# Limiting how many embedding gathers the GpSimd queue keeps outstanding

A Trainium2 kernel in raw Bass, reviewed for correctness before it was run.

## The reference

~~~python
import numpy as np
import jax
import jax.numpy as jnp
def _softmax(x, axis=-1):
    return jax.nn.softmax(x, axis=axis)
def _gelu(x):
    return jax.nn.gelu(x, approximate=True)
def _silu(x):
    return jax.nn.silu(x)
def _sigmoid(x):
    return jax.nn.sigmoid(x)
def _layernorm(x, axis=-1, eps=1e-05):
    m = jnp.mean(x, axis=axis, keepdims=True)
    v = jnp.var(x, axis=axis, keepdims=True)
    return (x - m) / jnp.sqrt(v + eps)
def _scatter_add(tgt, idx, src, axis=0):
    return tgt.at[idx].add(src)
def _segment_sum(src, seg, n):
    return jax.ops.segment_sum(src, seg, n)
kernel_name = 'mk_dlrm_tower_d1_rec_r8_107fd1'
def setup_inputs(seed: int=0):
    np.random.seed(seed)
    _w = jnp.asarray
    def _rec_inputs():
        import jax
        import jax.numpy as jnp
        _tk = jax.random.key(seed)
        dense_ctx = jax.random.normal(jax.random.fold_in(_tk, 190), (2048, 16), jnp.float32)
        ids = jnp.stack([jax.random.randint(jax.random.fold_in(_tk, 200 + f), (2048,), 0, v, jnp.int32) for f, v in enumerate([125000, 1250, 1000, 1000, 1000, 1000, 1250, 1250, 1250, 1000, 1000, 1250, 1000, 125000, 12500, 1250, 1250, 12500, 125000, 1000, 1250, 1000, 12500, 12500, 1250, 1250, 1000, 1250, 1250, 1250, 1250, 1250, 12500, 1250, 1000, 1250, 1000, 12500, 12500])], axis=1)
        tbl_0 = 0.05 * jax.random.normal(jax.random.fold_in(_tk, 500 + 0), (125000, 64), jnp.float32)
        tbl_1 = 0.05 * jax.random.normal(jax.random.fold_in(_tk, 500 + 1), (1250, 64), jnp.float32)
        tbl_2 = 0.05 * jax.random.normal(jax.random.fold_in(_tk, 500 + 2), (1000, 64), jnp.float32)
        tbl_3 = 0.05 * jax.random.normal(jax.random.fold_in(_tk, 500 + 3), (1000, 64), jnp.float32)
        tbl_4 = 0.05 * jax.random.normal(jax.random.fold_in(_tk, 500 + 4), (1000, 64), jnp.float32)
        tbl_5 = 0.05 * jax.random.normal(jax.random.fold_in(_tk, 500 + 5), (1000, 64), jnp.float32)
        tbl_6 = 0.05 * jax.random.normal(jax.random.fold_in(_tk, 500 + 6), (1250, 64), jnp.float32)
        tbl_7 = 0.05 * jax.random.normal(jax.random.fold_in(_tk, 500 + 7), (1250, 64), jnp.float32)
        tbl_8 = 0.05 * jax.random.normal(jax.random.fold_in(_tk, 500 + 8), (1250, 64), jnp.float32)
        tbl_9 = 0.05 * jax.random.normal(jax.random.fold_in(_tk, 500 + 9), (1000, 64), jnp.float32)
        tbl_10 = 0.05 * jax.random.normal(jax.random.fold_in(_tk, 500 + 10), (1000, 64), jnp.float32)
        tbl_11 = 0.05 * jax.random.normal(jax.random.fold_in(_tk, 500 + 11), (1250, 64), jnp.float32)
        tbl_12 = 0.05 * jax.random.normal(jax.random.fold_in(_tk, 500 + 12), (1000, 64), jnp.float32)
        tbl_13 = 0.05 * jax.random.normal(jax.random.fold_in(_tk, 500 + 13), (125000, 64), jnp.float32)
        tbl_14 = 0.05 * jax.random.normal(jax.random.fold_in(_tk, 500 + 14), (12500, 64), jnp.float32)
        tbl_15 = 0.05 * jax.random.normal(jax.random.fold_in(_tk, 500 + 15), (1250, 64), jnp.float32)
        tbl_16 = 0.05 * jax.random.normal(jax.random.fold_in(_tk, 500 + 16), (1250, 64), jnp.float32)
        tbl_17 = 0.05 * jax.random.normal(jax.random.fold_in(_tk, 500 + 17), (12500, 64), jnp.float32)
        tbl_18 = 0.05 * jax.random.normal(jax.random.fold_in(_tk, 500 + 18), (125000, 64), jnp.float32)
        tbl_19 = 0.05 * jax.random.normal(jax.random.fold_in(_tk, 500 + 19), (1000, 64), jnp.float32)
        tbl_20 = 0.05 * jax.random.normal(jax.random.fold_in(_tk, 500 + 20), (1250, 64), jnp.float32)
        tbl_21 = 0.05 * jax.random.normal(jax.random.fold_in(_tk, 500 + 21), (1000, 64), jnp.float32)
        tbl_22 = 0.05 * jax.random.normal(jax.random.fold_in(_tk, 500 + 22), (12500, 64), jnp.float32)
        tbl_23 = 0.05 * jax.random.normal(jax.random.fold_in(_tk, 500 + 23), (12500, 64), jnp.float32)
        tbl_24 = 0.05 * jax.random.normal(jax.random.fold_in(_tk, 500 + 24), (1250, 64), jnp.float32)
        tbl_25 = 0.05 * jax.random.normal(jax.random.fold_in(_tk, 500 + 25), (1250, 64), jnp.float32)
        tbl_26 = 0.05 * jax.random.normal(jax.random.fold_in(_tk, 500 + 26), (1000, 64), jnp.float32)
        tbl_27 = 0.05 * jax.random.normal(jax.random.fold_in(_tk, 500 + 27), (1250, 64), jnp.float32)
        tbl_28 = 0.05 * jax.random.normal(jax.random.fold_in(_tk, 500 + 28), (1250, 64), jnp.float32)
        tbl_29 = 0.05 * jax.random.normal(jax.random.fold_in(_tk, 500 + 29), (1250, 64), jnp.float32)
        tbl_30 = 0.05 * jax.random.normal(jax.random.fold_in(_tk, 500 + 30), (1250, 64), jnp.float32)
        tbl_31 = 0.05 * jax.random.normal(jax.random.fold_in(_tk, 500 + 31), (1250, 64), jnp.float32)
        tbl_32 = 0.05 * jax.random.normal(jax.random.fold_in(_tk, 500 + 32), (12500, 64), jnp.float32)
        tbl_33 = 0.05 * jax.random.normal(jax.random.fold_in(_tk, 500 + 33), (1250, 64), jnp.float32)
        tbl_34 = 0.05 * jax.random.normal(jax.random.fold_in(_tk, 500 + 34), (1000, 64), jnp.float32)
        tbl_35 = 0.05 * jax.random.normal(jax.random.fold_in(_tk, 500 + 35), (1250, 64), jnp.float32)
        tbl_36 = 0.05 * jax.random.normal(jax.random.fold_in(_tk, 500 + 36), (1000, 64), jnp.float32)
        tbl_37 = 0.05 * jax.random.normal(jax.random.fold_in(_tk, 500 + 37), (12500, 64), jnp.float32)
        tbl_38 = 0.05 * jax.random.normal(jax.random.fold_in(_tk, 500 + 38), (12500, 64), jnp.float32)
        _rk = jax.random.fold_in(_tk, 7)
        W_top1 = 0.0833333 * jax.random.normal(jax.random.fold_in(_tk, 801), (144, 512), jnp.float32)
        W_top2 = 0.0441942 * jax.random.normal(jax.random.fold_in(_tk, 802), (512, 256), jnp.float32)
        W_top3 = 0.0625 * jax.random.normal(jax.random.fold_in(_tk, 803), (256, 1), jnp.float32)
        b_top1 = jnp.zeros((512,), jnp.float32)
        b_top2 = jnp.zeros((256,), jnp.float32)
        return (dense_ctx, ids, tbl_0, tbl_1, tbl_2, tbl_3, tbl_4, tbl_5, tbl_6, tbl_7, tbl_8, tbl_9, tbl_10, tbl_11, tbl_12, tbl_13, tbl_14, tbl_15, tbl_16, tbl_17, tbl_18, tbl_19, tbl_20, tbl_21, tbl_22, tbl_23, tbl_24, tbl_25, tbl_26, tbl_27, tbl_28, tbl_29, tbl_30, tbl_31, tbl_32, tbl_33, tbl_34, tbl_35, tbl_36, tbl_37, tbl_38, W_top1, b_top1, W_top2, b_top2, W_top3)
    dense_ctx, ids, tbl_0, tbl_1, tbl_2, tbl_3, tbl_4, tbl_5, tbl_6, tbl_7, tbl_8, tbl_9, tbl_10, tbl_11, tbl_12, tbl_13, tbl_14, tbl_15, tbl_16, tbl_17, tbl_18, tbl_19, tbl_20, tbl_21, tbl_22, tbl_23, tbl_24, tbl_25, tbl_26, tbl_27, tbl_28, tbl_29, tbl_30, tbl_31, tbl_32, tbl_33, tbl_34, tbl_35, tbl_36, tbl_37, tbl_38, W_top1, b_top1, W_top2, b_top2, W_top3 = _rec_inputs()
    def _L0_rec_setup():
        import jax, jax.numpy as jnp
        import numpy as np
        B, F, E, UNITS = (1024, 39, 64, 128)
        key = jax.random.key(seed)
        k1, k2 = jax.random.split(key)
        embeds = jax.random.normal(k1, (B, F, E), dtype=jnp.float32)
        inner_w = jax.random.normal(k2, (UNITS, F), dtype=jnp.float32) * (2.0 / (UNITS + F)) ** 0.5
        return {'embeds': embeds, 'inner_w': inner_w}
    _L0_rec_all = _L0_rec_setup()
    _L0_rec_in = {k: v for k, v in _L0_rec_all.items() if k in ('inner_w',)}
    del _L0_rec_all
    return {'dense_ctx': dense_ctx, 'ids': ids, 'tbl_0': tbl_0, 'tbl_1': tbl_1, 'tbl_2': tbl_2, 'tbl_3': tbl_3, 'tbl_4': tbl_4, 'tbl_5': tbl_5, 'tbl_6': tbl_6, 'tbl_7': tbl_7, 'tbl_8': tbl_8, 'tbl_9': tbl_9, 'tbl_10': tbl_10, 'tbl_11': tbl_11, 'tbl_12': tbl_12, 'tbl_13': tbl_13, 'tbl_14': tbl_14, 'tbl_15': tbl_15, 'tbl_16': tbl_16, 'tbl_17': tbl_17, 'tbl_18': tbl_18, 'tbl_19': tbl_19, 'tbl_20': tbl_20, 'tbl_21': tbl_21, 'tbl_22': tbl_22, 'tbl_23': tbl_23, 'tbl_24': tbl_24, 'tbl_25': tbl_25, 'tbl_26': tbl_26, 'tbl_27': tbl_27, 'tbl_28': tbl_28, 'tbl_29': tbl_29, 'tbl_30': tbl_30, 'tbl_31': tbl_31, 'tbl_32': tbl_32, 'tbl_33': tbl_33, 'tbl_34': tbl_34, 'tbl_35': tbl_35, 'tbl_36': tbl_36, 'tbl_37': tbl_37, 'tbl_38': tbl_38, 'W_top1': W_top1, 'b_top1': b_top1, 'W_top2': W_top2, 'b_top2': b_top2, 'W_top3': W_top3, 'L0_rec_inner_w': _L0_rec_in['inner_w']}
def reference(dense_ctx, ids, tbl_0, tbl_1, tbl_2, tbl_3, tbl_4, tbl_5, tbl_6, tbl_7, tbl_8, tbl_9, tbl_10, tbl_11, tbl_12, tbl_13, tbl_14, tbl_15, tbl_16, tbl_17, tbl_18, tbl_19, tbl_20, tbl_21, tbl_22, tbl_23, tbl_24, tbl_25, tbl_26, tbl_27, tbl_28, tbl_29, tbl_30, tbl_31, tbl_32, tbl_33, tbl_34, tbl_35, tbl_36, tbl_37, tbl_38, W_top1, b_top1, W_top2, b_top2, W_top3, L0_rec_inner_w):
    import jax
    import jax.numpy as jnp
    def _L0_rec_ref(embeds, inner_w):
        import jax, jax.numpy as jnp
        import numpy as np
        B, F, E, UNITS = (1024, 39, 64, 128)
        delta = jnp.einsum('uf,bfe->bue', inner_w, embeds)
        lp = jnp.sum(delta * delta, axis=-1)
        return lp
    e = jnp.stack([tbl_0[ids[:, 0]], tbl_1[ids[:, 1]], tbl_2[ids[:, 2]], tbl_3[ids[:, 3]], tbl_4[ids[:, 4]], tbl_5[ids[:, 5]], tbl_6[ids[:, 6]], tbl_7[ids[:, 7]], tbl_8[ids[:, 8]], tbl_9[ids[:, 9]], tbl_10[ids[:, 10]], tbl_11[ids[:, 11]], tbl_12[ids[:, 12]], tbl_13[ids[:, 13]], tbl_14[ids[:, 14]], tbl_15[ids[:, 15]], tbl_16[ids[:, 16]], tbl_17[ids[:, 17]], tbl_18[ids[:, 18]], tbl_19[ids[:, 19]], tbl_20[ids[:, 20]], tbl_21[ids[:, 21]], tbl_22[ids[:, 22]], tbl_23[ids[:, 23]], tbl_24[ids[:, 24]], tbl_25[ids[:, 25]], tbl_26[ids[:, 26]], tbl_27[ids[:, 27]], tbl_28[ids[:, 28]], tbl_29[ids[:, 29]], tbl_30[ids[:, 30]], tbl_31[ids[:, 31]], tbl_32[ids[:, 32]], tbl_33[ids[:, 33]], tbl_34[ids[:, 34]], tbl_35[ids[:, 35]], tbl_36[ids[:, 36]], tbl_37[ids[:, 37]], tbl_38[ids[:, 38]]], axis=1)
    z = _L0_rec_ref(e, L0_rec_inner_w)
    z = z.reshape(z.shape[0], -1)
    h = jnp.concatenate([z, dense_ctx], axis=1)
    h = jnp.maximum(h @ W_top1 + b_top1, 0.0)
    h = jnp.maximum(h @ W_top2 + b_top2, 0.0)
    y = h @ W_top3
    return y
_drawn_inputs = setup_inputs
def setup_inputs(seed=0):
    import zlib
    import numpy as np
    out = dict(_drawn_inputs(seed))
    spreads = {'b_top1': (0.0, 0.344), 'b_top2': (0.0, 0.1)}
    factors = {'tbl_0': 7.667,
     'tbl_1': 6.316,
     'tbl_2': 7.191,
     'tbl_3': 8.0,
     'tbl_4': 6.245,
     'tbl_5': 7.473,
     'tbl_6': 6.799,
     'tbl_7': 6.71,
     'tbl_8': 6.822,
     'tbl_9': 7.213,
     'tbl_10': 6.627,
     'tbl_11': 7.554,
     'tbl_12': 7.503,
     'tbl_13': 8.0,
     'tbl_14': 7.05,
     'tbl_15': 6.046,
     'tbl_16': 6.225,
     'tbl_17': 7.23,
     'tbl_18': 6.545,
     'tbl_19': 8.0,
     'tbl_20': 6.564,
     'tbl_21': 7.459,
     'tbl_22': 6.405,
     'tbl_23': 6.855,
     'tbl_24': 6.506,
     'tbl_25': 7.432,
     'tbl_26': 6.481,
     'tbl_27': 5.987,
     'tbl_28': 7.94,
     'tbl_29': 6.66,
     'tbl_30': 8.0,
     'tbl_31': 6.829,
     'tbl_32': 7.129,
     'tbl_33': 6.942,
     'tbl_34': 6.631,
     'tbl_35': 7.569,
     'tbl_36': 6.833,
     'tbl_37': 7.87,
     'tbl_38': 7.973}
    for name, (base, spread) in spreads.items():
        noise = np.random.default_rng([zlib.crc32(name.encode()), seed]).standard_normal(out[name].shape)
        drawn = base * np.exp(spread * noise) if base else spread * noise
        out[name] = jnp.asarray(drawn.astype(out[name].dtype))
    for name, factor in factors.items():
        out[name] = (out[name] * factor).astype(out[name].dtype)
    return out
~~~

## The kernel before

This version passed the check below.

~~~python
from contextlib import ExitStack
import concourse.bass as bass
import numpy as np
from concourse import mybir
F32 = mybir.dt.float32
BF16 = mybir.dt.bfloat16
F16 = mybir.dt.float16
F32R = mybir.dt.float32r
I32 = mybir.dt.int32
ALU = mybir.AluOpType
ACT = mybir.ActivationFunctionType
AX = mybir.AxisListType
P = 128
B, F, E, U = 2048, 39, 64, 128
D, H1, H2 = 16, 512, 256
TB = 128
NB = 2 * TB
STEPS = B // NB
KP = 125
WIDE = (slice(0, 112), slice(112, KP))
PAIR_CH = [8] * 6 + [10] * 3
PAIRS = len(PAIR_CH)
N_ONEHOT = 2 * PAIRS
PARTS = 3
GROUPS = [(0, 1), (2, 3), (4, 5), (6, 7), (8,)]
NG = len(GROUPS)
GROUP_OF = {k: g for g, pairs in enumerate(GROUPS) for k in pairs}
IDS_PARTS = (slice(0, 12), slice(12, N_ONEHOT))
IDS_LAST_GROUP = (2, NG - 1)
GATHERS = F - N_ONEHOT
J = 3
EG = 22
PITCH = J * EG
KT = J * F
UG = 4
UNITS = 6
WIDTH = [min(UG, EG - UG * u) for u in range(UNITS)]
ROWS_J = [J] * (UNITS - 1) + [2]
QUADS = 16
XS = 3
STACKED_BY = [3 * 16] * UNITS
STACKED_IN = [sum(STACKED_BY[k::XS]) for k in range(XS)]
SQUARES = QUADS // 2
SUMS = QUADS // 4
L = 2 * QUADS
START = -6.5
JOBS = [("look", (n // 2, n % 2), -3.9 + 1.5 * n) for n in range(2 * PAIRS)]
JOBS += [("mlp", part, at) for part, at in enumerate((22.3, 23, 23.8, 24.6))]
assert len(JOBS) % 2 == 0
UNIT_AT = [QUADS * h + 3 * u for h in range(2) for u in range(UNITS)]
TURN_AT = [at - 6 for at in UNIT_AT]
HIGH_LAG = 0.3
STACK_HIGH_LAG = 0.5
STACK_TOP_LAG = 0.9
LOW_LAG = 0.5
STACK_LOW_LAG = 0.8
JOB_LAG = 0.4
FILL_LAG = 0.6
READ_LAG = -0.2
HOT_AT = [(-9.5, -8.5), (-0.5, 0.7), (4, 5), (9.5, 10.5), (15.5, 16.5)]
IDS_AT = (6, 17.5)
LOOKS = 2 * PAIRS
MLP_READS = [2, 4, 6, 7]
MLPS = MLP_READS[-1]
def mlp_jobs(s):
    for n, (kind, part, at) in enumerate(JOBS):
        if kind == "mlp":
            yield n, at - 20 if isinstance(s, int) and s == STEPS - 1 else at
def timetable(rows, s):
    steps = [(at + k * L, k, name, n) for k in (-1, 0, 1) for at, name, n in rows(s + k)
             if START <= at + k * L < START + L]
    return [step[1:] for step in sorted(steps, key=lambda step: step[0])]
def build(nc, tables, ids, ids_by_field, ids16, dense_t, w_t, w1, b1, w2, b2, w3, out):
    with ExitStack() as ctx:
        def sb(name, shape, dt):
            return ctx.enter_context(nc.sbuf_tensor(name, shape, dt))
        def pb(name, shape, dt):
            return ctx.enter_context(nc.psum_tensor(name, shape, dt))
        def sem(name):
            return ctx.enter_context(nc.semaphore(name))
        x_all = sb("x_all", [P, 4, F * PITCH], F32)
        x = [x_all[:, k, :] for k in range(4)]
        x_slots = [t.rearrange("p (f c) -> p f c", c=PITCH) for t in x]
        sq_all = sb("sq_all", [P, 2, TB * 16], F32)
        sq = [sq_all[:, k, :].rearrange("p (b e) -> p b e", e=16) for k in range(2)]
        in_x = x_all[0:KP, 2:4, :].rearrange("p k c -> p (k c)")
        in_sq = sq_all[0:KP, :, :].rearrange("p k c -> p (k c)")
        STAGE = 2 * 10 * E
        homes = [in_x[:, k * STAGE:] for k in range(4)] + [in_sq[:, k * STAGE:] for k in range(3)]
        home_of = [0, 1, 2, 3, 4, 5, 6, 4, 5]
        stage = [homes[home_of[k]][:, 0:2 * ch * E].rearrange("p (q c e) -> p q c e", q=2, c=ch)
                 for k, ch in enumerate(PAIR_CH)]
        idx = [sb(f"idx{k}", [P, F], I32) for k in range(4)]
        idh = sb("idh", [KP, N_ONEHOT, NB], F16)
        onehot = [sb("onehot0", [KP, 8 * 4 * NB], BF16), sb("onehot1", [KP, 10 * 4 * NB], BF16)]
        hot_of = [onehot[g % 2][:, 0:PAIR_CH[pairs[0]] * 2 * len(pairs) * NB]
                  .rearrange("p (c q b) -> p c q b", c=PAIR_CH[pairs[0]], b=NB) for g, pairs in enumerate(GROUPS)]
        table = [sb(f"table{k}", [KP, 2, ch, PARTS, E], BF16) for k, ch in enumerate(PAIR_CH)]
        row_no = {ch: sb(f"row_no{ch}", [KP, ch], F32) for ch in sorted(set(PAIR_CH))}
        xh = [sb(f"xh{k}", [KT, TB * UG], F32R) for k in range(2)]
        xl = [sb(f"xl{k}", [KT, TB * UG], F32R) for k in range(2)]
        xs = [sb(f"xs{k}", [KT, J, TB * UG], F32R) for k in range(XS)]
        ws_f = sb("ws_f", [KT, U], F32)
        ws = sb("ws", [KT, U], F32R)
        ident = sb("ident", [P, P], F32)
        ones = sb("ones", [P, P], F32)
        zp = sb("zp", [P, TB, SUMS], F32)
        z = [sb(f"z{k}", [P, NB], F32) for k in range(2)]
        dense_f = sb("dense_f", [P, NB], F32)
        dense = sb("dense", [P, NB], F32R)
        y = sb("y", [1, NB], F32)
        w1z = sb("w1z", [P, H1], F32)
        w1d = sb("w1d", [P, H1], F32R)
        w2s = sb("w2s", [P, H1 // P, H2], F32)
        w3s = sb("w3s", [P, H2 // P], F32)
        b1s = sb("b1s", [P, H1 // P], F32)
        b2s = sb("b2s", [P, H2 // P], F32)
        h1 = sb("h1", [P, H1 // P, NB], F32)
        w1d_f = h1[:, 0:2, :].rearrange("p k c -> p (k c)")
        h2 = sb("h2", [P, H2 // P, NB], F32)
        ids_f = onehot[1][0:N_ONEHOT, 0:2 * B].bitcast(I32)
        ids_h = h1[0:N_ONEHOT, :, :].rearrange("p k c -> p (k c)").bitcast(F16)
        delta = [pb(f"delta{k}", [P, 2, TB, UG], F32) for k in range(2)]
        turned = [pb(f"turned{k}", [P, TB * UG], F32) for k in range(2)]
        side = [pb(f"side{k}", [P, 512], F32) for k in range(2)]
        idx_in = [sem(f"idx_in{k}") for k in range(4)]
        gathered = [sem(f"gathered{k}") for k in range(4)]
        ids_raw_in = sem("ids_raw_in")
        ids_half = sem("ids_half")
        ids16_out = sem("ids16_out")
        ids_in = [sem(f"ids_in{part}") for part in range(2)]
        tables_in = [sem(f"tables_in{k}") for k in range(PAIRS)]
        ws_in = sem("ws_in")
        w1d_in = sem("w1d_in")
        dense_in = sem("dense_in")
        rest_in = sem("rest_in")
        bias_in = sem("bias_in")
        stored = sem("stored")
        pads_zero = sem("pads_zero")
        ones_set = sem("ones_set")
        dense_zero = sem("dense_zero")
        w1d_zero = sem("w1d_zero")
        ident_set = sem("ident_set")
        rows_set = sem("rows_set")
        part1 = sem("part1")
        rest1 = sem("rest1")
        part2 = sem("part2")
        split = sem("split")
        hot = sem("hot")
        looked = sem("looked")
        filled = sem("filled")
        turned_up = sem("turned_up")
        xh_ready = sem("xh_ready")
        xl_ready = sem("xl_ready")
        stacked = [sem(f"stacked{k}") for k in range(XS)]
        dense_high = sem("dense_high")
        dense_low = sem("dense_low")
        w_high = sem("w_high")
        w_low = sem("w_low")
        projected = sem("projected")
        squared = sem("squared")
        summed = sem("summed")
        z_ready = sem("z_ready")
        mlp_done = sem("mlp_done")
        mlp_read = sem("mlp_read")
        out_row = out.rearrange("b o -> o b")
        at_units = lambda s: s * 2 * UNITS
        at_quads = lambda s: s * 2 * QUADS
        at_looks = lambda s: (s + 1) * LOOKS
        at_groups = lambda s: (s + 1) * NG
        at_mlps = lambda s: (s - 1) * 4
        at_reads = lambda s: (s - 1) * MLPS
        def in_range(s, first=0, last=STEPS - 1):
            return not isinstance(s, int) or first <= s <= last
        def wait(eng, semaphore, value):
            if not isinstance(value, int) or value > 0:
                eng.wait_ge(semaphore, value)
        def wait_stacked(eng, s, h, u):
            if u < 0:
                u += UNITS
                h -= 1
            if isinstance(s, int) and 2 * s + h < 0:
                return
            eng.wait_ge(stacked[u % XS], (s * 2 + h) * STACKED_IN[u % XS] + sum(STACKED_BY[u % XS:u + 1:XS]))
        def wait_projected(eng, s, h, u):
            if u < 0:
                u += UNITS
                h -= 1
            if isinstance(s, int) and 2 * s + h < 0:
                return
            eng.wait_ge(projected, at_quads(s) + QUADS * h + min(3 * u + 3, QUADS))
        def supersteps(eng, step, first, last):
            assert (last - first) % 2 == 1
            with eng.Fori(0, (last - first + 1) // 2) as i:
                for k in range(2):
                    step(i * 2 + (first + k), (first + k) % 2)
        with nc.Block() as block:
            @block.sync
            def _(sp):
                def load_idx(s, k):
                    sp.dma_start(idx[k][:, :], ids[bass.ds((s * 2 + k % 2) * TB, TB), :]).then_inc(idx_in[k], 16)
                def load_ids(s, part):
                    fields = IDS_PARTS[part]
                    src = ids16[bass.ds(s, 1), fields, :].rearrange("s f b -> (s f b)")
                    for rows in WIDE:
                        sp.dma_start(idh[rows, fields, :].rearrange("p f b -> p (f b)"),
                                     src.partition_broadcast(rows.stop - rows.start)).then_inc(ids_in[part], 16)
                def load_dense(s):
                    for i in range(4):
                        sp.dma_start(dense_f[32 * i:32 * i + D, :], dense_t[:, bass.ds((s - 1) * NB, NB)]).then_inc(dense_in, 16)
                def stack_high(s, h, u):
                    sp.wait_ge(xh_ready, at_units(s) + UNITS * h + u + 1)
                    sp.nop(nofuse=True)
                    wait_projected(sp, s, h, u - XS)
                    w = TB * WIDTH[u]
                    sp.dma_start(xs[u % XS][F:2 * F, :, 0:w].bitcast(F32),
                                 xh[u % 2][:, 0:w].bitcast(F32)).then_inc(stacked[u % XS], 16)
                def stack_low(s, h, u):
                    sp.wait_ge(xl_ready, at_units(s) + UNITS * h + u + 1)
                    w = TB * WIDTH[u]
                    sp.dma_start(xs[u % XS][2 * F:3 * F, :, 0:w].bitcast(F32),
                                 xl[u % 2][:, 0:w].bitcast(F32)).then_inc(stacked[u % XS], 16)
                load_idx(0, 0)
                load_idx(0, 1)
                for k, ch in enumerate(PAIR_CH):
                    if k >= 7:
                        sp.wait_ge(split, k - 3 + 1)
                    for q in range(2):
                        for rows in WIDE:
                            sp.dma_start(stage[k][rows, q, :, :], tables[2 * k + q].rearrange("(p c) e -> p c e", c=ch)[rows, :, :]).then_inc(tables_in[k], 16)
                    if k == 3:
                        for i in range(3):
                            sp.dma_start(ws_f[F * i:F * i + F, :], w_t).then_inc(ws_in, 16)
                load_idx(1, 2)
                load_idx(1, 3)
                sp.wait_ge(hot, 3)
                load_ids(1, 0)
                sp.wait_ge(w1d_zero, 1)
                for i in range(4):
                    sp.dma_start(w1d_f[32 * i:32 * i + D, :], w1[P:P + D, :]).then_inc(w1d_in, 16)
                sp.wait_ge(hot, NG)
                load_ids(1, 1)
                sp.dma_start(w1z[:, :], w1[0:P, :]).then_inc(rest_in, 16)
                sp.dma_start(w2s[:, :, :], w2.rearrange("(k p) n -> p k n", p=P)).then_inc(rest_in, 16)
                with nc.allow_non_contiguous_dma(reason="small vectors, once"):
                    sp.dma_start(w3s[:, :], w3.rearrange("(k p) o -> p (k o)", p=P)).then_inc(rest_in, 16)
                    sp.dma_start(b1s[:, :], b1.rearrange("(k p) -> p k", p=P)).then_inc(bias_in, 16)
                    sp.dma_start(b2s[:, :], b2.rearrange("(k p) -> p k", p=P)).then_inc(bias_in, 16)
                def rows(s):
                    todo = []
                    if in_range(s):
                        todo += [(at + STACK_HIGH_LAG, "stack high", U) for U, at in enumerate(TURN_AT)]
                        todo += [(at + STACK_LOW_LAG, "stack low", U) for U, at in enumerate(TURN_AT)]
                    if in_range(s, last=STEPS - 3):
                        todo += [(QUADS * h - 5, "idx", h) for h in range(2)]
                        todo += [(IDS_AT[part], "ids", part) for part in range(2)]
                    if in_range(s, first=1, last=STEPS):
                        todo += [(-6.4, "dense", 0)]
                    return todo
                def step(s, p):
                    for k, name, n in timetable(rows, s):
                        if name == "stack high":
                            stack_high(s + k, n // UNITS, n % UNITS)
                        elif name == "stack low":
                            stack_low(s + k, n // UNITS, n % UNITS)
                        elif name == "idx":
                            slot = 2 * ((p + k) % 2) + n
                            sp.wait_ge(gathered[slot], (s + k - (p + k) % 2 + 2) * (8 * GATHERS))
                            sp.nop(nofuse=True)
                            load_idx(s + k + 2, slot)
                        elif name == "ids":
                            sp.wait_ge(hot, at_groups(s + k) + IDS_LAST_GROUP[n] + 1)
                            sp.nop(nofuse=True)
                            load_ids(s + k + 2, n)
                        else:
                            wait(sp, dense_low, s + k - 1)
                            sp.nop(nofuse=True)
                            load_dense(s + k)
                sp.wait_ge(dense_zero, 1)
                step(0, 0)
                step(1, 1)
                supersteps(sp, step, 2, STEPS - 3)
                step(STEPS - 2, 0)
                step(STEPS - 1, 1)
                step(STEPS, 0)
                sp.wait_ge(stored, 16 * STEPS)
            @block.gpsimd
            def _(pool):
                def gather(s, p, first=False):
                    for h in range(2):
                        k = 2 * p + h
                        if not first:
                            pool.wait_ge(turned_up, at_units(s - 2) + UNITS * (h + 1))
                        pool.wait_ge(idx_in[k], 16 if first else s * 8 + (16 - 8 * p))
                        if not first:
                            pool.nop(nofuse=True)
                        for f in range(N_ONEHOT, F):
                            pool.indirect_dma_start(
                                x_slots[k][:, f, 0:E], None, tables[f],
                                bass.IndirectOffsetOnAxis(idx[k][:, f:f + 1], 0),
                            ).then_inc(gathered[k], 16)
                for ch, rows in row_no.items():
                    pool.iota(rows[:, :], [[1, ch]], base=0, channel_multiplier=ch,
                              allow_small_or_imprecise_dtypes=True).then_inc(rows_set, 1)
                pool.wait_ge(ones_set, 1)
                pool.affine_select(ident[:, :], ones[:, :], [[-1, P]], ALU.is_equal, 0.0,
                                   base=0, channel_multiplier=1).then_inc(ident_set, 1)
                gather(0, 0, first=True)
                pool.wait_ge(split, 4)
                pool.wait_ge(ids16_out, 16)
                gather(1, 1, first=True)
                supersteps(pool, gather, 2, STEPS - 1)
            @block.tensor
            def _(pe):
                def free_bank(s, n):
                    known = isinstance(s, int)
                    for back in range(3):
                        for m in reversed(range(n if back == 0 else len(JOBS))):
                            kind, what = JOBS[m][:2]
                            there = not known or (s - back >= 1 if kind == "mlp" else -1 <= s - back < STEPS - 1)
                            if m % 2 == n % 2 and there:
                                if kind == "look":
                                    pe.wait_ge(filled, at_looks(s - back) + 2 * what[0] + what[1] + 1)
                                else:
                                    pe.wait_ge(mlp_read, at_reads(s - back) + MLP_READS[what])
                                return
                def look_up(s, n, k, h):
                    free_bank(s, n)
                    g = GROUP_OF[k]
                    if h == 0:
                        pe.wait_ge(hot, at_groups(s) + g + 1)
                    if isinstance(s, int) and s == -1 and h == 0:
                        pe.wait_ge(split, k + 1)
                    for q in range(2):
                        for c in range(PAIR_CH[k]):
                            mm = pe.matmul(side[n % 2][:, q * PARTS * E:(q + 1) * PARTS * E],
                                           hot_of[g][:, c, 2 * (k - GROUPS[g][0]) + q, h * TB:(h + 1) * TB],
                                           table[k][:, q, c, :, :].rearrange("p r e -> p (r e)"),
                                           start=c == 0, stop=c == PAIR_CH[k] - 1)
                    mm.then_inc(looked, 1)
                def mlp(s, n, part, p):
                    if part == 0:
                        pe.wait_ge(z_ready, 2 * s)
                        pe.wait_ge(dense_low, s)
                    free_bank(s, n)
                    bank = side[n % 2]
                    if part < 2:
                        for m in range(2):
                            cols = slice((2 * part + m) * P, (2 * part + m + 1) * P)
                            o = bank[:, m * NB:(m + 1) * NB]
                            pe.matmul(o, w1z[:, cols], z[1 - p][:, :], start=True, stop=False)
                            mm = pe.matmul(o, w1d[:, cols], dense[:, :], start=False, stop=True)
                    elif part == 2:
                        for m in range(2):
                            for k in range(H1 // P):
                                if m == 0:
                                    pe.wait_ge(mlp_read, at_reads(s) + k + 1)
                                mm = pe.matmul(bank[:, m * NB:(m + 1) * NB], w2s[:, k, m * P:(m + 1) * P],
                                               h1[:, k, :], start=k == 0, stop=k == H1 // P - 1)
                    else:
                        for k in range(H2 // P):
                            pe.wait_ge(mlp_read, at_reads(s) + MLP_READS[1] + k + 1)
                            mm = pe.matmul(bank[0:1, 0:NB], w3s[:, k:k + 1], h2[:, k, :],
                                           start=k == 0, stop=k == H2 // P - 1)
                    mm.then_inc(mlp_done, 1)
                def transpose(s, h, u, p):
                    k = 2 * p + h
                    if u == 0:
                        pe.wait_ge(gathered[k], (s - p + 2) * (8 * GATHERS))
                        pe.wait_ge(filled, at_looks(s) + h - 1)
                    wait(pe, xl_ready, at_units(s) + UNITS * h + u - 1)
                    o = turned[u % 2][0:KT, 0:TB * WIDTH[u]].rearrange("p (b g) -> p b g", g=WIDTH[u])
                    for g in range(WIDTH[u]):
                        e0 = UG * u + g
                        mm = pe.transpose(o[:, :, g], x[k][:, e0:e0 + EG * (KT - 1) + 1:EG], ident[:, :])
                    mm.then_inc(turned_up, 1)
                def project(s, h, n):
                    u = min(n // 3, UNITS - 1)
                    if n % 3 == 0:
                        wait_stacked(pe, s, h, u)
                    if n % 2 == 0:
                        wait(pe, squared, (s * 2 + h) * SQUARES + n // 2 - 1)
                    o = delta[n // 2 % 2][:, n % 2, :, :]
                    if n < QUADS - 1:
                        mm = pe.matmul(o.rearrange("p b g -> p (b g)"), ws[:, :], xs[u % XS][:, n % 3, :], start=True, stop=True)
                    else:
                        for j in range(2):
                            mm = pe.matmul(o[:, :, 2 * j:2 * j + 2], ws[:, :],
                                           xs[u % XS][:, j, 0:2 * TB].rearrange("p (b g) -> p b g", g=2), start=True, stop=True)
                    mm.then_inc(projected, 1)
                def rows(s):
                    todo = []
                    if in_range(s):
                        todo += [(at, "transpose", U) for U, at in enumerate(TURN_AT)]
                        todo += [(n, "project", n) for n in range(2 * QUADS)]
                    if in_range(s, last=STEPS - 2):
                        todo += [(at + JOB_LAG, "look up", n) for n, (kind, _, at) in enumerate(JOBS) if kind == "look"]
                    if in_range(s, first=1, last=STEPS):
                        todo += [(at + JOB_LAG, "mlp", n) for n, at in mlp_jobs(s)]
                    return todo
                def step(s, p):
                    for k, name, n in timetable(rows, s):
                        if name == "transpose":
                            transpose(s + k, n // UNITS, n % UNITS, (p + k) % 2)
                        elif name == "project":
                            project(s + k, n // QUADS, n % QUADS)
                        elif name == "look up":
                            look_up(s + k, n, *JOBS[n][1])
                        else:
                            mlp(s + k, n, JOBS[n][1], (p + k) % 2)
                pe.wait_ge(ident_set, 1)
                for n, (kind, what, _) in enumerate(JOBS):
                    if kind == "look":
                        look_up(-1, n, *what)
                pe.wait_ge(pads_zero, 2)
                pe.wait_ge(w_low, 1)
                step(0, 0)
                pe.wait_ge(pads_zero, 4)
                pe.wait_ge(w_low, 3)
                pe.wait_ge(rest_in, 16 * 3)
                step(1, 1)
                supersteps(pe, step, 2, STEPS - 3)
                step(STEPS - 2, 0)
                step(STEPS - 1, 1)
                step(STEPS, 0)
            @block.scalar
            def _(act):
                def high_half(s, h, u):
                    act.wait_ge(turned_up, at_units(s) + UNITS * h + u + 1)
                    wait_stacked(act, s, h, u - 2)
                    w = TB * WIDTH[u]
                    act.activation(xh[u % 2][:, 0:w], turned[u % 2][0:KT, 0:w], ACT.Copy).then_inc(xh_ready, 1)
                def stack_top(s, h, u):
                    act.wait_ge(xh_ready, at_units(s) + UNITS * h + u + 1)
                    wait_projected(act, s, h, u - XS)
                    w = TB * WIDTH[u]
                    act.dma_start(xs[u % XS][0:F, :, 0:w].bitcast(F32),
                                  xh[u % 2][:, 0:w].bitcast(F32)).then_inc(stacked[u % XS], 16)
                def square(s, h, m):
                    act.wait_ge(projected, at_quads(s) + QUADS * h + 2 * m + 2)
                    if m % 2 == 0:
                        wait(act, summed, (s * 2 + h) * SUMS + m // 2 - 1)
                    to = sq[m // 2 % 2][:, :, 8 * (m % 2):8 * (m % 2) + 8].rearrange("p b (q g) -> p q b g", g=UG)
                    act.activation(to, delta[m % 2][:, :, :, :], ACT.Square).then_inc(squared, 1)
                def read_mlp(s, n, part, p):
                    act.wait_ge(mlp_done, at_mlps(s) + part + 1)
                    bank = side[n % 2]
                    if part < 3:
                        to, bias = ((h1, b1s), (h1, b1s), (h2, b2s))[part]
                        for m in range(2):
                            k = 2 * part + m if part < 2 else m
                            act.activation(to[:, k, :], bank[:, m * NB:(m + 1) * NB], ACT.Relu,
                                           bias=bias[:, k:k + 1]).then_inc(mlp_read, 1)
                    else:
                        wait(act, stored, 16 * (s - 1))
                        act.activation(y[:, :], bank[0:1, 0:NB], ACT.Copy).then_inc(mlp_read, 1)
                        act.wait_ge(mlp_read, at_reads(s) + MLPS)
                        act.dma_start(out_row[:, bass.ds((s - 1) * NB, NB)], y[:, :]).then_inc(stored, 16)
                def split_dense(s):
                    act.wait_ge(dense_in, 64 * s)
                    wait(act, mlp_done, at_mlps(s - 1) + 2)
                    act.activation(dense[:, :], dense_f[:, :], ACT.Copy).then_inc(dense_high, 1)
                def rows(s):
                    todo = []
                    if in_range(s):
                        todo += [(at + HIGH_LAG, "high half", U) for U, at in enumerate(TURN_AT)]
                        todo += [(at + STACK_TOP_LAG, "stack top", U) for U, at in enumerate(TURN_AT)]
                        todo += [(2 * m + 1.3, "square", m) for m in range(2 * SQUARES)]
                    if in_range(s, first=1, last=STEPS):
                        todo += [(at + JOB_LAG + READ_LAG, "read mlp", n) for n, at in mlp_jobs(s)]
                        todo += [(-5.2, "dense", 0)]
                    return todo
                def step(s, p):
                    for k, name, n in timetable(rows, s):
                        if name == "high half":
                            high_half(s + k, n // UNITS, n % UNITS)
                        elif name == "stack top":
                            stack_top(s + k, n // UNITS, n % UNITS)
                        elif name == "square":
                            square(s + k, n // SQUARES, n % SQUARES)
                        elif name == "read mlp":
                            read_mlp(s + k, n, JOBS[n][1], (p + k) % 2)
                        else:
                            split_dense(s + k)
                act.dma_start(ids_f, ids_by_field).then_inc(ids_raw_in, 16)
                act.wait_ge(ids_raw_in, 16)
                act.activation(ids_h, ids_f, ACT.Copy).then_inc(ids_half, 1)
                act.wait_ge(ids_half, 1)
                act.dma_start(ids16.rearrange("s f b -> f s b"), ids_h.rearrange("f (s b) -> f s b", b=NB)).then_inc(ids16_out, 16)
                act.wait_ge(ids16_out, 16)
                for part, fields in enumerate(IDS_PARTS):
                    src = ids16[0:1, fields, :].rearrange("s f b -> (s f b)")
                    for rows_ in WIDE:
                        act.dma_start(idh[rows_, fields, :].rearrange("p f b -> p (f b)"),
                                      src.partition_broadcast(rows_.stop - rows_.start)).then_inc(ids_in[part], 16)
                for k in range(PAIRS + 1):
                    if k < PAIRS:
                        act.wait_ge(tables_in[k], 2 * 16 * len(WIDE))
                        act.activation(table[k][:, :, :, 0, :], stage[k], ACT.Copy).then_inc(part1, 1)
                    if k:
                        act.wait_ge(rest1, k)
                        act.activation(table[k - 1][:, :, :, 1, :], stage[k - 1], ACT.Copy).then_inc(part2, 1)
                    if k == 5:
                        act.wait_ge(ws_in, 48)
                        act.activation(ws[:, :], ws_f[:, :], ACT.Copy).then_inc(w_high, 1)
                act.wait_ge(w1d_in, 64)
                act.activation(w1d[:, :], w1d_f, ACT.Copy).then_inc(w_high, 1)
                step(0, 0)
                act.wait_ge(bias_in, 32)
                step(1, 1)
                supersteps(act, step, 2, STEPS - 3)
                step(STEPS - 2, 0)
                step(STEPS - 1, 1)
                step(STEPS, 0)
            @block.vector
            def _(dve):
                def make_hot(s, g, part):
                    pairs = GROUPS[g]
                    ch = PAIR_CH[pairs[0]]
                    if part == 0:
                        dve.wait_ge(ids_in[g >= 3], (s + 2) * (16 * len(WIDE)))
                        if g >= 2:
                            dve.wait_ge(looked, at_looks(s) + 2 * GROUPS[g - 2][-1] + 2)
                        elif not (isinstance(s, int) and s == -1):
                            dve.wait_ge(looked, at_looks(s - 1) + 2 * GROUPS[4 if g == 0 else 3][-1] + 2)
                    for c in range(part * ch // 2, (part + 1) * ch // 2):
                        ins = dve.tensor_scalar(hot_of[g][:, c, :, :], idh[:, 2 * pairs[0]:2 * pairs[-1] + 2, :],
                                                row_no[ch][:, c:c + 1], None, ALU.is_equal)
                    if part == 1:
                        ins.then_inc(hot, 1)
                def low_half(s, h, u):
                    dve.wait_ge(xh_ready, at_units(s) + UNITS * h + u + 1)
                    w = TB * WIDTH[u]
                    dve.tensor_tensor(xl[u % 2][:, 0:w], turned[u % 2][0:KT, 0:w], xh[u % 2][:, 0:w].bitcast(F32),
                                      ALU.subtract).then_inc(xl_ready, 1)
                def fill(s, n, k, h, p):
                    dve.wait_ge(looked, at_looks(s) + 2 * k + h + 1)
                    parts = side[n % 2][:, 0:2 * PARTS * E].rearrange("p (q r e) -> p q e r", q=2, r=PARTS)
                    dve.tensor_reduce(x_slots[2 * p + h][:, 2 * k:2 * k + 2, 0:E], parts, AX.X, ALU.add).then_inc(filled, 1)
                def add_up(s, h, r, p):
                    dve.wait_ge(squared, (s * 2 + h) * SQUARES + 2 * r + 2)
                    if r == 0:
                        wait(dve, z_ready, 2 * s + h)
                    dve.tensor_reduce(zp[:, :, r], sq[r % 2], AX.X, ALU.add).then_inc(summed, 1)
                    if r == SUMS - 1:
                        dve.wait_ge(summed, (s * 2 + h) * SUMS + SUMS)
                        dve.tensor_reduce(z[p][:, h * TB:(h + 1) * TB], zp[:, :, :], AX.X, ALU.add).then_inc(z_ready, 1)
                def split_dense(s):
                    dve.wait_ge(dense_high, s)
                    dve.tensor_tensor(dense[64:P, :], dense_f[64:P, :], dense[64:P, :].bitcast(F32), ALU.subtract).then_inc(dense_low, 1)
                def rows(s):
                    todo = []
                    if in_range(s):
                        todo += [(at + LOW_LAG, "low half", U) for U, at in enumerate(TURN_AT)]
                        todo += [(4 * r + 3.8, "add up", r) for r in range(2 * SUMS)]
                    if in_range(s, last=STEPS - 2):
                        todo += [(at + FILL_LAG, "fill", n) for n, (kind, _, at) in enumerate(JOBS) if kind == "look"]
                        todo += [(at, "hot", (g, part)) for g in range(1, NG) for part, at in enumerate(HOT_AT[g])]
                    if in_range(s, last=STEPS - 3):
                        todo += [(L + at, "hot first", part) for part, at in enumerate(HOT_AT[0])]
                    if in_range(s, first=1, last=STEPS):
                        todo += [(-4.7, "dense", 0)]
                    return todo
                def step(s, p):
                    for k, name, n in timetable(rows, s):
                        if name == "low half":
                            low_half(s + k, n // UNITS, n % UNITS)
                        elif name == "add up":
                            add_up(s + k, n // SUMS, n % SUMS, (p + k) % 2)
                        elif name == "fill":
                            fill(s + k, n, *JOBS[n][1], (p + k + 1) % 2)
                        elif name == "hot":
                            make_hot(s + k, *n)
                        elif name == "hot first":
                            make_hot(s + k + 1, 0, n)
                        else:
                            split_dense(s + k)
                dve.memset(ones[:, :], 1.0).then_inc(ones_set, 1)
                dve.memset(dense_f[:, :], 0.0).then_inc(dense_zero, 1)
                for t in x_slots[0:2]:
                    dve.memset(t[:, :, E:PITCH], 0.0).then_inc(pads_zero, 1)
                dve.wait_ge(rows_set, len(row_no))
                make_hot(-1, 0, 0)
                make_hot(-1, 0, 1)
                dve.wait_ge(ids16_out, 16)
                dve.memset(w1d_f, 0.0).then_inc(w1d_zero, 1)
                def fill_first(pair):
                    for n, (kind, what, _) in enumerate(JOBS):
                        if kind == "look" and what[0] == pair:
                            fill(-1, n, *what, 0)
                for k in range(PAIRS + 1):
                    if k < PAIRS:
                        dve.wait_ge(part1, k + 1)
                        dve.tensor_tensor(stage[k], stage[k], table[k][:, :, :, 0, :], ALU.subtract).then_inc(rest1, 1)
                    if k:
                        dve.wait_ge(part2, k)
                        dve.tensor_tensor(table[k - 1][:, :, :, 2, :], stage[k - 1], table[k - 1][:, :, :, 1, :],
                                          ALU.subtract).then_inc(split, 1)
                    if k == 6:
                        dve.wait_ge(w_high, 1)
                        dve.tensor_tensor(ws[0:F, :], ws_f[0:F, :], ws[0:F, :].bitcast(F32), ALU.subtract).then_inc(w_low, 1)
                    if k >= 2:
                        fill_first(k - 2)
                    if k in (1, 3, 5, 7):
                        for part in range(2):
                            make_hot(-1, (k + 1) // 2, part)
                fill_first(PAIRS - 1)
                for t in x_slots[2:4]:
                    dve.memset(t[:, :, E:PITCH], 0.0).then_inc(pads_zero, 1)
                make_hot(0, 0, 0)
                make_hot(0, 0, 1)
                dve.wait_ge(w_high, 2)
                for i in (1, 3):
                    dve.tensor_tensor(w1d[32 * i:32 * i + D, :], w1d_f[32 * i:32 * i + D, :],
                                      w1d[32 * i:32 * i + D, :].bitcast(F32), ALU.subtract).then_inc(w_low, 1)
                step(0, 0)
                step(1, 1)
                supersteps(dve, step, 2, STEPS - 3)
                step(STEPS - 2, 0)
                step(STEPS - 1, 1)
                step(STEPS, 0)
def kernel(**inputs):
    import concourse.bacc as bacc
    from concourse.bass_utils import run_bass_kernel_spmd as run
    nc = bacc.Bacc("TRN2", target_bir_lowering=False, num_devices=1, dynamic_dma_scratch_size=8192)
    arrays = {}
    def put(name, a):
        a = np.ascontiguousarray(a)
        arrays[name] = a
        return nc.dram_tensor(name, a.shape, mybir.dt.from_np(a.dtype), kind="ExternalInput").ap()
    small = []
    for ch in PAIR_CH:
        small += [f for f in range(F) if inputs[f"tbl_{f}"].shape[0] == KP * ch and f not in small][:2]
    slots = small + [f for f in range(F) if f not in small]
    ids = np.asarray(inputs["ids"])
    tables = [put(f"tbl_{f}", inputs[f"tbl_{f}"]) for f in slots]
    args = [
        put("ids", ids[:, slots]),
        put("ids_by_field", ids[:, small].T),
        nc.dram_tensor("ids16", (STEPS, N_ONEHOT, NB), F16, kind="Internal").ap(),
        put("dense_t", np.asarray(inputs["dense_ctx"]).T),
        put("w_t", np.asarray(inputs["L0_rec_inner_w"])[:, slots].T),
    ]
    args += [put(n, inputs[n]) for n in ("W_top1", "b_top1", "W_top2", "b_top2", "W_top3")]
    out = nc.dram_tensor("out", (B, 1), F32, kind="ExternalOutput").ap()
    build(nc, tables, *args, out)
    r = run(nc, [arrays], core_ids=[0])
    return r.results[0]["out"]
~~~

## The change

Each superstep issues 21 indirect gathers per half-batch from the GpSimd queue, and until now all 21 were issued back to back. The change caps the outstanding gathers at `IN_FLIGHT = 2`: before gather number n of a slot is issued, the GpSimd engine waits until `gathered[k]` shows that gather n-2 is done. The base of the wait follows the slot's earlier rounds, `(s - p) * (8 * GATHERS)`. The aim is to keep the shared DMA engines from being flooded, so that the latency-critical stacking copies get through sooner.

~~~diff
--- before.py
+++ after.py
@@ -27,8 +27,9 @@
 GROUP_OF = {k: g for g, pairs in enumerate(GROUPS) for k in pairs}
 IDS_PARTS = (slice(0, 12), slice(12, N_ONEHOT))
 IDS_LAST_GROUP = (2, NG - 1)
 GATHERS = F - N_ONEHOT
+IN_FLIGHT = 2
 J = 3
 EG = 22
 PITCH = J * EG
 KT = J * F
@@ -294,8 +295,13 @@
                         pool.wait_ge(idx_in[k], 16 if first else s * 8 + (16 - 8 * p))
                         if not first:
                             pool.nop(nofuse=True)
                         for f in range(N_ONEHOT, F):
+                            if f >= N_ONEHOT + IN_FLIGHT:
+                                done = 16 * (f - N_ONEHOT - IN_FLIGHT + 1)
+                                pool.wait_ge(gathered[k], done if first else (s - p) * (8 * GATHERS) + done)
+                                if not first:
+                                    pool.nop(nofuse=True)
                             pool.indirect_dma_start(
                                 x_slots[k][:, f, 0:E], None, tables[f],
                                 bass.IndirectOffsetOnAxis(idx[k][:, f:f + 1], 0),
                             ).then_inc(gathered[k], 16)
~~~

## The check

The check is the build for the chip, then a run in the instruction-level simulator with its race detector on. The run must end, and the outputs must be finite and agree with the reference within bounds. The ways it can end:

A. it passes
B. a data race: two accesses to the same memory (SBUF, PSUM or DRAM) that nothing orders, a PSUM bank conflict among them
C. a semaphore race: a wait that different increments can meet, or an increment or clear that is not ordered with a wait and can change what the wait sees
D. deadlock or hang: instructions wait on each other for ever, whether the build finds the cycle, the simulator stops, or the run times out
E. NaN or inf turns up in an output or on the way
F. wrong values: finite, but they differ from the reference by more than the check allows
G. a read of memory that was never written or still holds another tile's data, or an access out of bounds
H. the build refuses the kernel: no space, an operand or instruction that the hardware rules do not allow, or a check of the builder such as low-precision accumulation
I. the chip stops the program with an error

## The review, before the run

The only changed code is the inner loop of `gather`, so the risk lies in `gathered[k]`, the waits on it, and what the extra waits do to the rest of the schedule.

**Arithmetic of the waits.** `GATHERS = 39 - 18 = 21`, so one round adds 21 × 16 = 336 to `gathered[k]`, and `8 * GATHERS = 168`.
- Slot `k = 2*p + h` is used every second superstep. Before superstep s its count is `(s - p)/2 * 336 = (s - p) * 168`, which matches the new base.
- For `first` (s=0,p=0 and s=1,p=1) the base is 0, also right.
- The first throttled gather is f=20 with `done = 16`. The last is f=38 with `done = 304`, when 20 gathers (320) have been issued. No wait asks for more than has been issued.

**Deadlock.** Each new wait depends only on gathers already issued by the same queue. Those gathers need nothing further from PE, ACT or DVE. The later `split`, `ids16_out` and `turned_up` waits only come later in time. This is safe.

**Who may satisfy each wait.** This is the doubtful place.
- At f=20, `pool.wait_ge(gathered[k], done ...)` asks for base+16. Gathers f=18 and f=19 are both outstanding on the same semaphore, and each will add 16. Nothing orders the completion of one before the other.
- The wait at base+16 can therefore be met by f=18, by f=19, or on the chip by a mixture of single engine increments from both.
- The pattern repeats: at f=21 the wait is base+32 with up to base+48 possible. All 19 throttled gathers of every round have this form, starting with `gather(0, 0, first=True)`.
- The Trainium skill's "DMA: Bandwidth & Descriptors" page describes exactly this. With two DMAs in flight on one semaphore, an intermediate value does not say which has landed, and the remedy is one semaphore per in-flight slot. It also says that sharing a queue does not order completions.

**Comparison with the rest of the kernel.** Every other DMA semaphore is waited on only at a value that needs all increments issued so far.
- `tables_in[k]` has one semaphore per pair.
- `rest_in` is waited on at 48 and `bias_in` is a separate semaphore at 32, although both are filled from the same SP queue.
- `dense_in` is waited on at 64*s, `ids_in` at multiples of 32, and `stacked` is split in three.
- `gathered[k]` was previously waited on only at multiples of 336, in `transpose` and `load_idx`. The new waits are the first partial ones.

**Data hazards.**
- No buffer is reused on the strength of the partial wait. Each gather writes its own field `x_slots[k][:, f, 0:E]`.
- PE still reads after the full count, `pe.wait_ge(gathered[k], (s - p + 2) * (8 * GATHERS))`.
- `load_idx` overwrites `idx[slot]` only after the full count as well.
- Slot reuse is still guarded by `turned_up`. Values would come out right even if the throttle opened early, so the ambiguity concerns the semaphore and not the tensors.

**Build.** The waits inside the `Fori` are followed by `pool.nop(nofuse=True)`, as the existing dynamic waits on this queue are. Counts stay at or below 4 × 336 = 1344. No shape, dtype, allocation or numerics change.

**Least trusted place:** `pool.wait_ge(gathered[k], done if first else ...)`, a partial count on a semaphore with two unordered DMA increments pending. It would pass only if the detector takes same-queue gathers as completing in order.

A 0.15, B 0.03, C 0.77, D 0.02, E 0.005, F 0.005, G 0.005, H 0.01, I 0.005

Forecast: C.

## The result

The version failed with a semaphore race.

~~~text
SemaphoreRace: Pool (I-849) waits for semaphore $104 gathered0 >= 16, which can be met by Pool (I-843) (incremented it to 16) and also by Pool (I-846) (incremented it to 32): on hardware the wait may pass after either.
~~~

## The repair

A later version passed the same check. Against the failing version:

~~~diff
--- before.py
+++ after.py
@@ -28,7 +28,7 @@
 IDS_PARTS = (slice(0, 12), slice(12, N_ONEHOT))
 IDS_LAST_GROUP = (2, NG - 1)
 GATHERS = F - N_ONEHOT
-IN_FLIGHT = 2
+BATCH = 4
 J = 3
 EG = 22
 PITCH = J * EG
@@ -296,8 +296,8 @@
                         if not first:
                             pool.nop(nofuse=True)
                         for f in range(N_ONEHOT, F):
-                            if f >= N_ONEHOT + IN_FLIGHT:
-                                done = 16 * (f - N_ONEHOT - IN_FLIGHT + 1)
+                            done = 16 * (f - N_ONEHOT)
+                            if done and (f - N_ONEHOT) % BATCH == 0:
                                 pool.wait_ge(gathered[k], done if first else (s - p) * (8 * GATHERS) + done)
                                 if not first:
                                     pool.nop(nofuse=True)
~~~

## Why

The fault is the pairing of one shared semaphore per slot with a wait for less than everything issued on it. `gathered[k]` receives 16 from every gather of the slot. The new line `done = 16 * (f - N_ONEHOT - IN_FLIGHT + 1)` asks for one gather fewer than has been issued.

The first case is `gather(0, 0, first=True)` with h = 0, so k = 0.
- f = 18 and f = 19 are issued without a throttle wait. Each will add 16 to `gathered0`.
- At f = 20, `done = 16 * (20 - 18 - 2 + 1) = 16`. With `first` true the base is 0, so the queue waits for 16.
- Both gathers may still be in flight, and nothing orders their completions.

This matches the message. The wait `gathered0 >= 16` can be met by one Pool DMA that brought the count to 16 and by another that brought it to 32. On `gathered0` the value 16 belongs to this wait alone, because later rounds start from a base of at least `2 * (8 * GATHERS) = 336`. The two incrementing instructions are therefore the gathers of f = 18 and f = 19.

By reading, all 19 throttled gathers of every round have the same form. The report names only one of them.

The repair moves the wait and changes its value. With `done = 16 * (f - N_ONEHOT)`, the value equals 16 times the number of gathers already issued in the round. The condition `if done and (f - N_ONEHOT) % BATCH == 0:` places the wait before gathers number 4, 8, 12, 16 and 20. The first wait in a slot asks for 64 when exactly four gathers have been issued. Nothing short of all four can reach 64, so the order of their completion no longer matters. After the wait the slot's semaphore is quiet, and the next batch starts from a known count.

Across rounds the base is sound as before. `pool.wait_ge(turned_up, at_units(s - 2) + UNITS * (h + 1))` follows transposes that themselves waited for the full count of the previous round.

This is a cure and not a silenced check: the wait now means that all named gathers have landed. It also alters the scheme. The sliding window of two becomes a drain after every four gathers, and 19 waits per slot and round become five.

Renaming `IN_FLIGHT` to `BATCH`, and the choice of 4 over 2, do not remove the fault. By the same arithmetic a batch of 2 would also wait for everything issued (not run). A true sliding window of two could use two semaphores per slot, used alternately, with each wait covering all increments issued on its semaphore (not run). The base `(s - p) * (8 * GATHERS)` and the `nop` lines are unchanged and play no part in the race.

The evidence does not settle whether the throttle makes the kernel faster, in either form. It also does not show whether the failing version would have given correct values.

## On a chip

The ambiguity is real on a chip: the Trainium skill's "DMA: Bandwidth & Descriptors" says that a DMA's 16 increments come from engines finishing independently, and that two DMAs in flight on one semaphore can let a wait pass before the earlier one has landed. By the code the harm here would be only a looser cap on outstanding gathers, because no tensor is read or reused on the partial count and `transpose` and `load_idx` still wait for the full one. No chip run is shown.

## The review in hindsight

The review was right and named the wait the tool reported. The deciding step was "Gathers f=18 and f=19 are both outstanding on the same semaphore, and each will add 16", set against the wait at base+16. Comparing it with the other DMA semaphores, each waited on only at the total issued so far, showed what had changed in kind.

The review kept 0.15 for the chance that same-queue gathers count as completing in order. The run closes that: both incrementing instructions are on Pool, and the checker does not order them. It also kept semaphore ambiguity apart from tensor hazards, which separated C from B. No real flaw stands out.

## What to carry to other kernels

When a change adds a throttle or an early wait on a DMA semaphore, compare the awaited value with the total of increments that any engine can have issued on that semaphore by the time the wait passes. If the value is smaller, check whether different DMAs can meet the wait; they may, even when one queue issued them all and no data depends on it. Two remedies to consider are a wait for everything issued, in batches, as in the repair here, and a semaphore for each in-flight slot, which the Trainium skill's "DMA: Bandwidth & Descriptors" advises.
